# Layer-1 expert gating: spreading the gates over the hidden rows by a DRAM round trip, with the multiply split between two engines

A Trainium2 kernel in Tile, reviewed for correctness before it was run.

## The reference

~~~python
import numpy as np
import jax
import jax.numpy as jnp
def _softmax(x, axis=-1):
    return jax.nn.softmax(x, axis=axis)
def _gelu(x):
    return jax.nn.gelu(x, approximate=True)
def _silu(x):
    return jax.nn.silu(x)
def _sigmoid(x):
    return jax.nn.sigmoid(x)
def _layernorm(x, axis=-1, eps=1e-05):
    m = jnp.mean(x, axis=axis, keepdims=True)
    v = jnp.var(x, axis=axis, keepdims=True)
    return (x - m) / jnp.sqrt(v + eps)
def _scatter_add(tgt, idx, src, axis=0):
    return tgt.at[idx].add(src)
def _segment_sum(src, seg, n):
    return jax.ops.segment_sum(src, seg, n)
kernel_name = 'mk_xattn_ffn_d2_seqx_r8_ca89b7'
def setup_inputs(seed: int=0):
    np.random.seed(seed)
    _w = jnp.asarray
    def _rec_inputs():
        import jax
        import jax.numpy as jnp
        _rk = jax.random.key(seed)
        x = 7.22e-05 + 1 * jax.random.normal(jax.random.fold_in(_rk, 1), (64, 128, 128), jnp.float32)
        _lenS = 128 - jax.random.randint(jax.random.fold_in(_rk, 7), (64,), 0, max(1, 128 // 4) + 1, jnp.int32)
        _lenS2 = 120 - jax.random.randint(jax.random.fold_in(_rk, 8), (64,), 0, max(1, 120 // 4) + 1, jnp.int32)
        fside_BxSxS_0 = 4.13588e-05 + 0.999923 * jax.random.normal(jax.random.fold_in(_rk, 11), (64, 128, 128), jnp.float32)
        _ctx_1024P = jax.random.normal(jax.random.fold_in(_rk, 12), (64, 16, 128), jnp.float32)
        _ctx_1024c = jax.random.dirichlet(jax.random.fold_in(_rk, 512), 0.3 * jnp.ones((16,), jnp.float32), (64, 120))
        _ctx_1024t = jnp.einsum('bsk,bkd->bsd', _ctx_1024c, _ctx_1024P)
        _ctx_1024t = _ctx_1024t * jax.lax.rsqrt(jnp.mean(jnp.square(_ctx_1024t)) + 1e-12) * 0.953939
        ctx_1024 = -0.000761806 + 0.999296 * (_ctx_1024t + 0.3 * jax.random.normal(jax.random.fold_in(_rk, 612), (64, 120, 128), jnp.float32))
        return (x, fside_BxSxS_0, ctx_1024)
    x, fside_BxSxS_0, ctx_1024 = _rec_inputs()
    def _L0_xattn_setup():
        import jax, jax.numpy as jnp
        import numpy as np
        DIM = 128
        HEADS = 16
        HEAD_DIM = DIM // HEADS
        B, N1, N2, SLOTS = (8, 128, 128, 64)
        key = jax.random.key(seed)
        ks = jax.random.split(key, 12)
        s = 1.0 / np.sqrt(DIM)
        return {'x1': jax.random.normal(ks[0], (B, N1, DIM), dtype=jnp.float32), 'x2': jax.random.normal(ks[1], (B, N2, DIM), dtype=jnp.float32), 'memory_k': jax.random.normal(ks[2], (B, SLOTS, DIM), dtype=jnp.float32), 'memory_v': jax.random.normal(ks[3], (B, SLOTS, DIM), dtype=jnp.float32), 'Wq': jax.random.normal(ks[4], (DIM, DIM), dtype=jnp.float32) * s, 'bq': jnp.zeros((DIM,), dtype=jnp.float32), 'Wk': jax.random.normal(ks[5], (DIM, DIM), dtype=jnp.float32) * s, 'bk': jnp.zeros((DIM,), dtype=jnp.float32), 'Wv': jax.random.normal(ks[6], (DIM, DIM), dtype=jnp.float32) * s, 'bv': jnp.zeros((DIM,), dtype=jnp.float32), 'Wp': jax.random.normal(ks[7], (DIM, DIM), dtype=jnp.float32) * s, 'bp': jnp.zeros((DIM,), dtype=jnp.float32)}
    _L0_xattn_all = _L0_xattn_setup()
    _L0_xattn_in = {k: v for k, v in _L0_xattn_all.items() if k in ('Wq', 'bq', 'Wk', 'bk', 'Wv', 'bv', 'Wp', 'bp')}
    del _L0_xattn_all
    def _L0_ffn_setup():
        import jax, jax.numpy as jnp
        import numpy as np
        TOP_K = 2
        key = jax.random.key(seed)
        k1, k2, k3, k4 = jax.random.split(key, 4)
        B, S, H, F, E = (2, 256, 128, 352, 8)
        hidden_states = jax.random.normal(k1, (B, S, H), dtype=jnp.float32)
        wqkv = jax.random.normal(k2, (3 * E, H), dtype=jnp.float32) * 0.02
        w1 = jax.random.normal(k3, (E, 2 * F, H), dtype=jnp.float32) * 0.02
        w2 = jax.random.normal(k4, (E, H, F), dtype=jnp.float32) * 0.02
        return {'hidden_states': hidden_states, 'wqkv': wqkv, 'w1': w1, 'w2': w2}
    _L0_ffn_all = _L0_ffn_setup()
    _L0_ffn_in = {k: v for k, v in _L0_ffn_all.items() if k in ('wqkv', 'w1', 'w2')}
    del _L0_ffn_all
    def _L1_xattn_setup():
        import jax, jax.numpy as jnp
        import numpy as np
        D_MODEL = 128
        NUM_HEADS = 16
        def _split_heads(x, num_heads):
            B, S, D = x.shape
            return x.reshape(B, S, num_heads, D // num_heads).transpose(0, 2, 1, 3)
        key = jax.random.key(seed)
        ks = jax.random.split(key, 11)
        B, S, D = (2, 256, D_MODEL)
        s = 1.0 / np.sqrt(D)
        return {'queries': jax.random.normal(ks[0], (B, S, D), jnp.float32), 'keys': jax.random.normal(ks[1], (B, S, D), jnp.float32), 'values': jax.random.normal(ks[2], (B, S, D), jnp.float32), 'W_q': jax.random.normal(ks[3], (D, D), jnp.float32) * s, 'b_q': jnp.zeros((D,), jnp.float32), 'W_k': jax.random.normal(ks[4], (D, D), jnp.float32) * s, 'b_k': jnp.zeros((D,), jnp.float32), 'W_v': jax.random.normal(ks[5], (D, D), jnp.float32) * s, 'b_v': jnp.zeros((D,), jnp.float32), 'W_o': jax.random.normal(ks[6], (D, D), jnp.float32) * s, 'b_o': jnp.zeros((D,), jnp.float32)}
    _L1_xattn_all = _L1_xattn_setup()
    _L1_xattn_in = {k: v for k, v in _L1_xattn_all.items() if k in ('W_q', 'b_q', 'W_k', 'b_k', 'W_v', 'b_v', 'W_o', 'b_o')}
    del _L1_xattn_all
    def _L1_ffn_setup():
        import jax, jax.numpy as jnp
        import numpy as np
        E = 8
        K = 2
        R = 64
        ALPHA = 128.0
        SCALING = ALPHA / R
        key = jax.random.key(seed)
        k0, k1, k2, k3 = jax.random.split(key, 4)
        B, S, D = (4, 512, 128)
        x = jax.random.normal(k0, (B, S, D), jnp.float32)
        Wg = jax.random.normal(k1, (E, D), jnp.float32) * 0.02
        bg = jnp.zeros((E,), jnp.float32)
        W1 = jax.random.normal(k2, (E, R, D), jnp.float32) * (1.0 / np.sqrt(D))
        W2 = jax.random.normal(k3, (E, D, R), jnp.float32) * 0.02
        return {'x': x, 'Wg': Wg, 'bg': bg, 'W1': W1, 'W2': W2}
    _L1_ffn_all = _L1_ffn_setup()
    _L1_ffn_in = {k: v for k, v in _L1_ffn_all.items() if k in ('Wg', 'bg', 'W1', 'W2')}
    del _L1_ffn_all
    return {'x': x, 'fside_BxSxS_0': fside_BxSxS_0, 'ctx_1024': ctx_1024, 'L0_xattn_Wq': _L0_xattn_in['Wq'], 'L0_xattn_bq': _L0_xattn_in['bq'], 'L0_xattn_Wk': _L0_xattn_in['Wk'], 'L0_xattn_bk': _L0_xattn_in['bk'], 'L0_xattn_Wv': _L0_xattn_in['Wv'], 'L0_xattn_bv': _L0_xattn_in['bv'], 'L0_xattn_Wp': _L0_xattn_in['Wp'], 'L0_xattn_bp': _L0_xattn_in['bp'], 'L0_ffn_wqkv': _L0_ffn_in['wqkv'], 'L0_ffn_w1': _L0_ffn_in['w1'], 'L0_ffn_w2': _L0_ffn_in['w2'], 'L1_xattn_W_q': _L1_xattn_in['W_q'], 'L1_xattn_b_q': _L1_xattn_in['b_q'], 'L1_xattn_W_k': _L1_xattn_in['W_k'], 'L1_xattn_b_k': _L1_xattn_in['b_k'], 'L1_xattn_W_v': _L1_xattn_in['W_v'], 'L1_xattn_b_v': _L1_xattn_in['b_v'], 'L1_xattn_W_o': _L1_xattn_in['W_o'], 'L1_xattn_b_o': _L1_xattn_in['b_o'], 'L1_ffn_Wg': _L1_ffn_in['Wg'], 'L1_ffn_bg': _L1_ffn_in['bg'], 'L1_ffn_W1': _L1_ffn_in['W1'], 'L1_ffn_W2': _L1_ffn_in['W2']}
def reference(x, fside_BxSxS_0, ctx_1024, L0_xattn_Wq, L0_xattn_bq, L0_xattn_Wk, L0_xattn_bk, L0_xattn_Wv, L0_xattn_bv, L0_xattn_Wp, L0_xattn_bp, L0_ffn_wqkv, L0_ffn_w1, L0_ffn_w2, L1_xattn_W_q, L1_xattn_b_q, L1_xattn_W_k, L1_xattn_b_k, L1_xattn_W_v, L1_xattn_b_v, L1_xattn_W_o, L1_xattn_b_o, L1_ffn_Wg, L1_ffn_bg, L1_ffn_W1, L1_ffn_W2):
    import jax
    import jax.numpy as jnp
    def _L0_xattn_ref(x1, x2, memory_k, memory_v, Wq, bq, Wk, bk, Wv, bv, Wp, bp):
        import jax, jax.numpy as jnp
        import numpy as np
        DIM = 128
        HEADS = 16
        HEAD_DIM = DIM // HEADS
        B, N1, N2, SLOTS = (8, 128, 128, 64)
        Bn, Nq, C = x1.shape
        H, D = (HEADS, HEAD_DIM)
        scale = D ** (-0.5)
        q = (x1 @ Wq + bq).reshape(Bn, Nq, H, D).transpose(0, 2, 1, 3)
        k = x2 @ Wk + bk
        v = x2 @ Wv + bv
        k = jnp.concatenate([k, memory_k], axis=1)
        v = jnp.concatenate([v, memory_v], axis=1)
        Nkv = k.shape[1]
        k = k.reshape(Bn, Nkv, H, D).transpose(0, 2, 1, 3)
        v = v.reshape(Bn, Nkv, H, D).transpose(0, 2, 1, 3)
        attn = jnp.einsum('bhqd,bhkd->bhqk', q, k) * scale
        attn = jax.nn.softmax(attn, axis=-1)
        out = jnp.einsum('bhqk,bhkd->bhqd', attn, v)
        out = out.transpose(0, 2, 1, 3).reshape(Bn, Nq, C)
        return out @ Wp + bp
    def _L0_ffn_ref(hidden_states, wqkv, w1, w2):
        import jax, jax.numpy as jnp
        import numpy as np
        TOP_K = 2
        b, s, h = hidden_states.shape
        E = w1.shape[0]
        mixed = hidden_states @ wqkv.T
        q, k, v = jnp.split(mixed, 3, axis=-1)
        q = q.astype(jnp.float32)
        k = k.astype(jnp.float32)
        v = v.astype(jnp.float32)
        attn = jax.nn.softmax(q[..., :, None] * k[..., None, :], axis=-1)
        logits = jnp.einsum('bsej,bsj->bse', attn, v).reshape(-1, E)
        top_logits, idx = jax.lax.top_k(logits, TOP_K)
        scores = jax.nn.softmax(top_logits.astype(jnp.float32), axis=-1).astype(hidden_states.dtype)
        N = b * s
        x = hidden_states.reshape(N, h)
        token_ids = jnp.repeat(jnp.arange(N), TOP_K)
        expert_ids = idx.reshape(-1)
        x_rep = x[token_ids]
        out = jnp.zeros_like(x_rep)
        for e in range(E):
            h1 = x_rep @ w1[e].T
            a, g = jnp.split(h1, 2, axis=-1)
            he = jax.nn.silu(a) * g @ w2[e].T
            out = out + jnp.where((expert_ids == e)[:, None], he, jnp.zeros((), out.dtype))
        out = out * scores.reshape(-1, 1)
        combined = out.reshape(N, TOP_K, h).sum(axis=1)
        return combined.reshape(b, s, h)
    def _L1_xattn_ref(queries, keys, values, W_q, b_q, W_k, b_k, W_v, b_v, W_o, b_o):
        import jax, jax.numpy as jnp
        import numpy as np
        D_MODEL = 128
        NUM_HEADS = 16
        def _split_heads(x, num_heads):
            B, S, D = x.shape
            return x.reshape(B, S, num_heads, D // num_heads).transpose(0, 2, 1, 3)
        H = NUM_HEADS
        Q = _split_heads(queries @ W_q.T + b_q, H)
        K = _split_heads(keys @ W_k.T + b_k, H)
        V = _split_heads(values @ W_v.T + b_v, H)
        d = Q.shape[-1]
        scores = jnp.einsum('bhqd,bhkd->bhqk', Q, K) / jnp.sqrt(jnp.asarray(d, Q.dtype))
        attn = jax.nn.softmax(scores, axis=-1)
        out = jnp.einsum('bhqk,bhkd->bhqd', attn, V)
        B, _, S, _ = out.shape
        out = out.transpose(0, 2, 1, 3).reshape(B, S, -1)
        return out @ W_o.T + b_o
    def _L1_ffn_ref(x, Wg, bg, W1, W2):
        import jax, jax.numpy as jnp
        import numpy as np
        E = 8
        K = 2
        R = 64
        ALPHA = 128.0
        SCALING = ALPHA / R
        orig_shape = x.shape
        D = orig_shape[-1]
        xf = x.reshape(-1, D)
        logits = xf @ Wg.T + bg
        top_gates, top_idx = jax.lax.top_k(logits, K)
        top_gates = jax.nn.softmax(top_gates, axis=-1)
        h = jax.nn.gelu(jnp.einsum('nd,erd->enr', xf, W1), approximate=False)
        eout = SCALING * jnp.einsum('enr,edr->ned', h, W2)
        sel = jnp.take_along_axis(eout, top_idx[:, :, None], axis=1)
        out = jnp.sum(top_gates[:, :, None] * sel, axis=1)
        return out.reshape(orig_shape)
    x = x + _L0_xattn_ref(_layernorm(x, axis=-1), fside_BxSxS_0, ctx_1024, ctx_1024, L0_xattn_Wq, L0_xattn_bq, L0_xattn_Wk, L0_xattn_bk, L0_xattn_Wv, L0_xattn_bv, L0_xattn_Wp, L0_xattn_bp)
    x = x + _L0_ffn_ref(_layernorm(x, axis=-1), L0_ffn_wqkv, L0_ffn_w1, L0_ffn_w2)
    x = x + _L1_xattn_ref(_layernorm(x, axis=-1), ctx_1024, ctx_1024, L1_xattn_W_q, L1_xattn_b_q, L1_xattn_W_k, L1_xattn_b_k, L1_xattn_W_v, L1_xattn_b_v, L1_xattn_W_o, L1_xattn_b_o)
    x = x + _L1_ffn_ref(_layernorm(x, axis=-1), L1_ffn_Wg, L1_ffn_bg, L1_ffn_W1, L1_ffn_W2)
    return x
_drawn_inputs = setup_inputs
def setup_inputs(seed=0):
    import zlib
    import numpy as np
    out = dict(_drawn_inputs(seed))
    spreads = {'L0_xattn_bq': (0.0, 0.282),
     'L0_xattn_bk': (0.0, 0.433),
     'L0_xattn_bv': (0.0, 0.1),
     'L0_xattn_bp': (0.0, 0.1),
     'L1_xattn_b_q': (0.0, 0.324),
     'L1_xattn_b_k': (0.0, 0.8),
     'L1_xattn_b_v': (0.0, 0.1),
     'L1_xattn_b_o': (0.0, 0.1),
     'L1_ffn_bg': (0.0, 0.1)}
    factors = {'L0_ffn_wqkv': 6.669, 'L0_ffn_w1': 6.176, 'L0_ffn_w2': 5.792}
    for name, (base, spread) in spreads.items():
        noise = np.random.default_rng([zlib.crc32(name.encode()), seed]).standard_normal(out[name].shape)
        drawn = base * np.exp(spread * noise) if base else spread * noise
        out[name] = jnp.asarray(drawn.astype(out[name].dtype))
    for name, factor in factors.items():
        out[name] = (out[name] * factor).astype(out[name].dtype)
    return out
~~~

## The kernel before

This version passed the check below.

Parts that the change does not touch are left out, as marked.

~~~python
from contextlib import ExitStack
import concourse.bass as bass
import concourse.tile as tile
from concourse import mybir
from concourse.masks import make_identity
from concourse._compat import with_exitstack
F32 = mybir.dt.float32
I32 = mybir.dt.int32
AF = mybir.ActivationFunctionType
ALU = mybir.AluOpType
AX = mybir.AxisListType
PSUM = bass.MemoryType.PSUM
ET = mybir.EngineType
ORDERED = {ET.PE, ET.Activation, ET.DVE, ET.Pool}
B = 64
GB = 4
NG = B // GB
S = 128
D = 128
H = 16
HD = 8
NV = 2
NS = 4
KF = 128
KC = 120
E = 8
ROW = D + E
F = 352
NF = 3
TT = 256
CAP = B * S + TT
NTL = (2 * B * S + E * (TT - 1)) // TT
GA = 10
NA = (2 * GA * GB * S - E * (TT - 1)) // TT
R = 64
EPS = 1e-5
SCALE = HD ** -0.5
BIG = 3.0e38
@with_exitstack
def transformer_kernel(ctx, tc, a, out):
    nc = tc.nc
    const = ctx.enter_context(tc.tile_pool(name="const", bufs=1))
    resid = ctx.enter_context(tc.tile_pool(name="resid", bufs=1))
    xg = []
    for g in range(NG):
        t = resid.tile([S, GB, D], F32, name=f"x_{g}", tag=f"x_{g}")
# ... lines 47 to 54 left out
    ident = const.tile([128, 128], F32, name="ident")
    make_identity(nc, ident)
    power = const.tile([128, 1], F32, name="power")
    nc.vector.memset(power, -0.5)
    def load_const(name, shape, src):
        t = const.tile(shape, F32, name=f"c_{name}", tag=f"c_{name}")
# ... lines 61 to 73 left out
    stat = ctx.enter_context(tc.tile_pool(name="stat", bufs=4))
    rows = ctx.enter_context(tc.tile_pool(name="rows", bufs=2))
    class Norm:
        def __init__(self, n):
            self.mv = const.tile([S, B, 2], F32, name=f"mv_{n}", tag=f"mv_{n}")
            self.rstd = const.tile([S, B], F32, name=f"rstd_{n}", tag=f"rstd_{n}")
            self.n = n
            self.halves = {}
        def stats(self, b):
            if self.n < 2:
                if b % GB == 0:
                    self.halves[b // GB] = stat.tile(
# ... lines 86 to 89 left out
            st = stat.tile([S, 6], F32, name="st", tag="st")
            nc.vector.bn_stats(st, xg[b // GB][:, b % GB, :])
            nc.vector.bn_aggr(self.mv[:, b, :], st)
        def alone(self, b0, b1, xn):
            for b in range(b0, b1):
                st = stat.tile([S, 6], F32, name="st", tag="st")
# ... lines 96 to 105 left out
        def put_together(self, g):
# ... lines 107 to 109 left out
            d = stat.tile([S, 2, GB], F32, name="d", tag="d")
# ... lines 111 to 131 left out
        def normed(self, g, pool=rows, bufs=2, width=D, xn=None, js=range(GB)):
            if xn is None:
                xn = pool.tile([S, GB, width], F32, name="xn", tag="xn", bufs=bufs)
# ... lines 135 to 146 left out
    keep = ctx.enter_context(tc.tile_pool(name="keep", bufs=1))
    K2, VS, NM = [], [], []
    for s in range(2):
        k = keep.tile([128, NV, GB, KF + KC], F32, name=f"k2_{s}", tag=f"k2_{s}")
        K2.append(k)
        v = keep.tile([KF, GB, H // 2, 2, 32], F32, name=f"v_{s}", tag=f"v_{s}")
        VS.append([v])
        m = keep.tile([S, 2, 128], F32, name=f"nm_{s}", tag=f"nm_{s}")
# ... lines 155 to 185 left out
    def attention(layer, w, norm, first, aside):
# ... lines 187 to 190 left out
        with ExitStack() as es:
            work = es.enter_context(tc.tile_pool(name=f"work{layer}", bufs=2))
            banks = es.enter_context(tc.tile_pool(name=f"banks{layer}", bufs=8, space=PSUM))
            k2 = [t[:, :, :, :nk] for t in K2]
            vs = [[cv[0][:n0]] for cv in VS]
            if first:
                for s in range(2):
                    v = work.tile([128, GB, H // 2, 2, 32], F32, name="vc", tag="vc")
# ... lines 199 to 202 left out
            def loads(g):
                n = KF if first else KC
                t = work.tile([D, GB, n], F32, name="kvT", tag="kvT")
# ... lines 206 to 221 left out
            def mtile():
                return banks.tile([128, 512], F32, name="bank", tag="bank")
            def prep_x(g):
                xnT = work.tile([D, GB * S], F32, name="xnT", tag="xnT", bufs=1)
                norm.turned(normed.pop(g), mtile(), xnT)
                xnTs[g] = xnT
                q4s[g] = work.tile([128, GB, NS, S], F32, name="q4", tag="q4", bufs=3 if first else 2)
                if not first:
                    qfs[g] = work.tile([128, GB, S], F32, name="qf", tag="qf")
# ... lines 231 to 249 left out
            def prep_heads(g):
                k4s[g] = work.tile([128, NS, GB, KC], F32, name="k4", tag="k4")
# ... lines 252 to 257 left out
            def prep_batch(j):
                if j == 0:
                    xnT = work.tile([D, GB * S], F32, name="xnT", tag="xnT", bufs=1)
                    xnTs[0] = xnT
                    q4s[0] = work.tile([128, GB, NS, S], F32, name="q4", tag="q4", bufs=3)
# ... lines 263 to 384 left out
            def values(b, v):
# ... lines 386 to 390 left out
                for i in range(2):
                    for c, (_, n) in enumerate(chunks):
                        for ra in range(4):
                            nc.tensor.matmul(
                                pav[32 * ra : 32 * ra + 32, v * S : (v + 1) * S],
                                lhsT=vs[g % 2][c][:, j, 4 * v + ra, i, :],
# ... lines 397 to 399 left out
            def out1(b):
                ov = rows.tile([128, NV * S], F32, name="ov", tag="ov")
                nc.scalar.copy(ov, pavs.pop(b)[:, : NV * S])
                ots[b] = ov
            def out2(b):
                ov = ots.pop(b)
                pt = mtile()
                for v in range(NV):
                    nc.tensor.transpose(pt[:, v * 128 : (v + 1) * 128], ov[:, v * S : (v + 1) * S], ident)
                pt = pt[:, : NV * 128].rearrange("q (h w) -> q h w", w=16)
                rs = stat.tile([S, H], F32, name="rs", tag="rs")
                aside.probe = rs[0:1, 0:1]
                nc.vector.reciprocal(rs, pt[:, :, HD])
                o = rows.tile([S, H, HD], F32, name="o", tag="o")
                nc.vector.tensor_tensor(
                    o, pt[:, :, 0:HD], rs.unsqueeze(2).to_broadcast([S, H, HD]), ALU.mult
                )
                pts[b] = o
            def out3(b):
                pt = mtile()
                nc.tensor.transpose(pt[:, :S], pts.pop(b).rearrange("q h d -> q (h d)"), ident)
                oT = rows.tile([D, S], F32, name="oT", tag="oT")
                nc.scalar.copy(oT, pt[:, :S])
                oTs[b] = oT
            def out4(b):
                po = mtile()
                nc.tensor.matmul(po[:, :D], lhsT=oTs.pop(b), rhs=w["wo"], start=True, stop=True)
                pos_[b] = po
            def out5(b):
# ... lines 429 to 435 left out
            def biased(g):
                nc.gpsimd.tensor_tensor(
                    xg[g], xg[g], w["bo"].unsqueeze(1).to_broadcast([S, GB, D]), ALU.add
                )
            if first:
# ... lines 441 to 450 left out
            else:
                ps_[0] = work.tile([128, nc_, 4, 512], F32, name="p", tag="p")
# ... lines 453 to 460 left out
            for it in range(B + 5):
# ... lines 462 to 466 left out
                def rounds(*which):
                    ba = it if it < B else None
                    bc = it - 2 if 0 <= it - 2 < B else None
                    for r in which:
                        if ba is not None or bc is not None:
# ... lines 472 to 474 left out
                if 2 <= it <= B + 1 and it - 2 not in ps_:
                    ps_[it - 2] = work.tile([128, nc_, 4, 512], F32, name="p", tag="p")
# ... lines 477 to 480 left out
                if first:
# ... lines 482 to 496 left out
                    aside.end(it, work, mtile)
                else:
                    on(3, *vals)
                    rounds(0, 1)
# ... lines 501 to 517 left out
    QM = 2 * GB
    order = const.tile([128, E], F32, name="order")
    for e in range(E):
        nc.vector.memset(order[:, e : e + 1], float(E - e))
    class Router:
        def __init__(self, pool, layer, norm, nlog, wr, logits, chosen, xnT_of, parts, when=(8, 9)):
            self.rp = pool
            self.norm, self.nlog, self.wr = norm, nlog, wr
            self.when, self.layer = when, layer
# ... lines 527 to 542 left out
        def sent(self):
            while self.last or min(self.due[:2]) < 1 << 30:
                if self.last:
                    self.last.pop(0)(self.probe)
                yield self.t + (2 if self.t < 2 * B else 1)
        def front(self):
            for q, gs in enumerate(self.parts):
                for u, g in enumerate(gs):
# ... lines 551 to 558 left out
                    if u == 0:
                        self.lg[q] = self.rp.tile([S, QM, 3 * E], F32, name="lg", tag="lg", bufs=2)[
# ... lines 561 to 565 left out
                    for j in range(GB):
                        nc.tensor.matmul(
                            pl[:, j * self.nlog : (j + 1) * self.nlog],
                            lhsT=xnT[:, j * S : (j + 1) * S], rhs=self.wr, start=True, stop=True,
                        )
                    nc.vector.tensor_copy(
# ... lines 572 to 585 left out
        def tl(self, name, n, w=E):
            return self.rp.tile([S, QM, w], F32, name=name, tag=name)[:, :n, :]
        def best(self, lg, n, l):
            tl = self.tl
            def wide(x):
                return x.to_broadcast([S, n, E])
            order_b = order.unsqueeze(1).to_broadcast([S, n, E])
            def first_at(l, m, name):
                eq = tl("eq", n)
# ... lines 595 to 615 left out
            nc.vector.tensor_tensor(e2, m2, m1, ALU.subtract)
            nc.scalar.activation(e2, e2, AF.Exp)
            yield 0
            l += [one1, one2, e2]
# ... lines 620 to 625 left out
    def logits0(rt, mix, n, l):
        shape = [S, n, E, E]
        q = mix[:, :, 0:E].unsqueeze(3).to_broadcast(shape)
        k = mix[:, :, E : 2 * E].unsqueeze(2).to_broadcast(shape)
        v = mix[:, :, 2 * E : 3 * E].unsqueeze(2).to_broadcast(shape)
        p = rt.rp.tile([S, QM, E, E], F32, name="pp", tag="pp")[:, :n]
        r1, r2 = rt.tl("r1", n), rt.tl("r2", n)
        nc.gpsimd.tensor_tensor(p, q, k, ALU.mult)
        yield 0
        nc.vector.tensor_reduce(r1, p, AX.X, ALU.max)
        nc.gpsimd.tensor_tensor(p, p, r1.unsqueeze(3).to_broadcast(shape), ALU.subtract)
        yield 0
        nc.scalar.activation(p, p, AF.Exp)
        yield 0
        nc.vector.tensor_reduce(r1, p, AX.X, ALU.add)
        nc.gpsimd.tensor_tensor(p, p, v, ALU.mult)
        yield 0
        nc.vector.tensor_reduce(r2, p, AX.X, ALU.add)
        yield 0
        nc.vector.reciprocal(r1, r1)
        nc.vector.tensor_tensor(r2, r2, r1, ALU.mult)
        l.append(r2)
    def logits1(rt, lg, n, l):
        nc.vector.tensor_tensor(lg, lg, bg.unsqueeze(1).to_broadcast([S, n, E]), ALU.add)
        l.append(lg)
        yield 0
    hbm = ctx.enter_context(tc.tile_pool(name="hbm", bufs=1, space=bass.MemoryType.DRAM))
    xs = hbm.tile([E * CAP, ROW], F32, name="xs", tag="xs")
    ys = hbm.tile([NTL * TT, D], F32, name="ys", tag="ys")
    place = ctx.enter_context(tc.tile_pool(name="place", bufs=1))
    at = place.tile([S, B, 2], I32, name="at", tag="at")
    posns = place.tile([S, 2, B], F32, name="posns", tag="posns")
    chosen = place.tile([S, 2, B, E], F32, name="chosen", tag="chosen")
    spacer = place.tile([1, 1], F32, name="spacer", tag="spacer")
    zero = place.tile([S, 2, ROW], F32, name="zero", tag="zero")
    nc.vector.memset(zero, 0.0)
    filled = []
    DEEP = 4
    scatters, spare = [], []
    def scatter(probe, j, k, xn):
        if probe is None:
            nc.gpsimd.memset(spacer, 0.0)
        else:
            nc.gpsimd.tensor_copy(spacer, probe)
        s = nc.gpsimd.indirect_dma_start(
            xs, bass.IndirectOffsetOnAxis(at[:, j, k : k + 1], 0), xn, None
        )
        if scatters:
            tc.declare_no_dep(
                s.ins, group="scatters", keep=[scatters[-DEEP].ins] if len(scatters) >= DEEP else [],
                reason="rows of their own",
            )
        tc.add_to_no_dep_group("scatters", s.ins)
        scatters.append(s)
    def dispatch(rt, q0, n, made, one1, one2, e2):
        m = rt.tl("m", n)
        nc.vector.tensor_tensor(m, one1, one2, ALU.add)
        two = [rt.tl(f"share{k}", n) for k in range(2)]
        for k, (one, share) in enumerate(zip((one1, one2), rt.shares(e2, n))):
            nc.gpsimd.tensor_copy(chosen[:, k, q0 : q0 + n, :], one)
            nc.gpsimd.tensor_tensor(two[k], one, share.to_broadcast([S, n, E]), ALU.mult)
        for u, xn in enumerate(made):
            part = slice(u * GB, u * GB + GB)
            nc.gpsimd.tensor_tensor(xn[:, :, D:], two[0][:, part, :], two[1][:, part, :], ALU.add)
        yield 0
        pm = rt.mtile()[:, : 2 * n * E].rearrange("p (u q e) -> p u q e", u=2, e=E)
        for u, w in enumerate((upper, ones)):
            nc.tensor.matmul(
                pm[:, u].rearrange("p q e -> p (q e)"), lhsT=w, rhs=m.rearrange("p q e -> p (q e)"),
                start=True, stop=True,
            )
        counts = rt.rp.tile([S, 2, E, QM], F32, name="counts", tag="counts")[:, :, :, :n]
        nc.vector.tensor_copy(counts, pm.rearrange("p u q e -> p u e q"))
        yield 0
        sums = rt.rp.tile([S, 1 + E * QM], F32, name="sums", tag="sums")[:, : 1 + E * n]
        nc.vector.memset(sums[:, 0:1], 0.0)
        flat = rt.rp.tile([S, E * QM], F32, name="flat", tag="flat")[:, : E * n]
# ... lines 703 to 708 left out
        start = rt.rp.tile([S, E], F32, name="start", tag="start")
        nc.vector.tensor_tensor(start, filled[-1] if filled else first_row, low[:, :, 0], ALU.subtract)
        after = place.tile([S, E], F32, name=f"filled_{q0}", tag=f"filled_{q0}")
        nc.vector.tensor_tensor(after, start, high[:, :, n - 1], ALU.add)
        filled.append(after)
        yield 0
        row = rt.rp.tile([S, E, QM], F32, name="row", tag="row")[:, :, :n]
        nc.vector.tensor_tensor(row, low, counts[:, 0], ALU.add)
        nc.vector.tensor_tensor(row, row, start.unsqueeze(2).to_broadcast([S, E, n]), ALU.add)
        yield 0
        for k, one in enumerate((one1, one2)):
# ... lines 720 to 725 left out
    rp = ctx.enter_context(tc.tile_pool(name="route", bufs=1))
    until_tiles = ctx.enter_context(ExitStack())
    lists_ = until_tiles.enter_context(tc.tile_pool(name="lists", bufs=1))
    back = place.tile([S, B, 2], I32, name="back", tag="back")
    def small(name, shape, dt=F32):
        return lists_.tile(shape, dt, name=name, tag=name)
    TILES = {}
    U = CAP // TT
    ROUND = 1.5 * 2**23
    row_number = lists_.tile([128, 1], F32, name="row_number", tag="row_number")
# ... lines 736 to 740 left out
    def tiles_before(top, name, more):
# ... lines 742 to 747 left out
        nc.vector.tensor_tensor(
            used, count.unsqueeze(2).to_broadcast(shape), steps256.unsqueeze(1).to_broadcast(shape),
            ALU.is_gt,
        )
# ... lines 752 to 758 left out
    def tile_list(name, n, begin, off):
# ... lines 760 to 764 left out
        nc.vector.tensor_tensor(
            ge, t.unsqueeze(2).to_broadcast(shape),
            begin[0:1, :E].unsqueeze(1).to_broadcast(shape), ALU.is_ge,
        )
        nc.vector.tensor_reduce(te, ge, AX.X, ALU.add)
        yield
        nc.vector.tensor_scalar(te, te, 1.0, None, ALU.subtract)
        nc.vector.tensor_tensor(ge, ge, off[0:1, :].unsqueeze(1).to_broadcast(shape), ALU.mult)
        yield
        nc.vector.tensor_reduce(tr, ge, AX.X, ALU.max)
# ... lines 775 to 786 left out
    def tile_list_by_number(s, n):
        shape = [S, U, E]
        u = steps256.unsqueeze(2).to_broadcast(shape)
        one, at_ = small("one", shape), small("used", [S, E, U])
        one_, at_ = (t.rearrange("p a b -> p (a b)") for t in (one, at_))
# ... lines 792 to 794 left out
        nc.vector.tensor_scalar(n256, n, float(TT), None, ALU.mult)
        nc.vector.tensor_tensor(one, u, s256.unsqueeze(1).to_broadcast(shape), ALU.is_ge)
        yield
        nc.vector.tensor_tensor(at, n256.unsqueeze(1).to_broadcast(shape), u, ALU.is_gt)
        nc.vector.tensor_tensor(one, one, at, ALU.mult)
        yield
# ... lines 801 to 807 left out
        yield
        nc.vector.tensor_tensor(one, at, order.unsqueeze(1).to_broadcast(shape), ALU.mult)
        nc.vector.tensor_reduce(te, one_, AX.X, ALU.add)
        yield
# ... lines 812 to 821 left out
    def lists():
# ... lines 823 to 833 left out
        top = filled[-1]
        nt = tiles_before(top, "b", True)
        yield
        in_a, cut = small("in_a", [S, E]), small("cut", [S, 1 + E])
# ... lines 838 to 848 left out
        for k in range(2):
            got, pos = [], posns[:, k]
            for n, col in enumerate((first, move, order)):
                yield
                prod, by = small("prod", wide), small(f"by_{n}", [S, B])
                nc.vector.tensor_tensor(prod, chosen[:, k], col.unsqueeze(1).to_broadcast(wide), ALU.mult)
                yield
                nc.vector.tensor_reduce(by, prod, AX.X, ALU.add)
# ... lines 857 to 866 left out
            nc.vector.tensor_tensor(
                prod, order.unsqueeze(1).to_broadcast(wide), o.unsqueeze(2).to_broadcast(wide), ALU.is_gt
            )
            yield
            nc.vector.tensor_tensor(prod, prod, u.unsqueeze(2).to_broadcast(wide), ALU.add)
            nc.vector.tensor_tensor(prod, prod, in_a.unsqueeze(1).to_broadcast(wide), ALU.max)
            yield
            nc.vector.tensor_tensor(prod, prod, nt.unsqueeze(1).to_broadcast(wide), ALU.min)
            nc.vector.tensor_reduce(u, prod, AX.X, ALU.add)
            yield
# ... lines 877 to 884 left out
    SLOTS = 5
    READY = []
    def tile_stage(work, mtile):
# ... lines 888 to 890 left out
        def slot(t):
            if t % SLOTS < 3:
                s = work.tile([128, GB, NS, S], F32, name="q4", tag="q4", bufs=3)
                return s.rearrange("p b s q -> p (b s q)")
            s = work.tile([128, GB, H // 2, 2, 32], F32, name="vc", tag="vc")
            return s.rearrange("p b h i w -> p (b h i w)")
        def fetch(t):
            te_i, tr_i = TILES["a" if t < NA else "b"]
            u = (slice(0, 1), slice(t, t + 1)) if t < NA else (slice(t - NA, t - NA + 1), slice(0, 1))
            e = value(te_i[u], E - 1)
            r = value(tr_i[u], E * CAP - TT)
# ... lines 902 to 905 left out
            xT_of[t] = s[:, n + 2 * TT : n + 3 * TT]
            share = s[:, n + 3 * TT : n + 3 * TT + 2].rearrange("p (h d) -> p h d", h=2)
            first_ = scatters[: 2 * GA * GB]
            assert len(first_) == 2 * GA * GB
            for dst, src in ((x, xs[bass.ds(r, TT), :D]), (share, xs[bass.ds(r, TT), bass.ds(e + D, 1)])):
                f = nc.sync.dma_start(dst, src.rearrange("(h p) d -> p h d", p=S))
                if t < NA:
                    tc.declare_no_dep(
# ... lines 914 to 917 left out
                if dst is x:
                    nc.sync.dma_start(
                        w.rearrange("p c f -> p (c f)"),
                        a["w12"][bass.ds(e, 1)].rearrange("e p f -> p (e f)"),
                    )
            w_of[t], x_of[t], share_of[t], y_of[t] = w, x, share, y
        def zeros(e):
            r = value(TILES["top"][:, e : e + 1], E * CAP - TT)
            z = nc.sync.dma_start(xs[bass.ds(r, TT)].rearrange("(h p) d -> p h d", p=S), zero)
            tc.declare_no_dep(z.ins, group="scatters", reason="rows of no token")
            tc.add_to_no_dep_group("scatters", z.ins)
        def turn(t):
            x = x_of.pop(t)
            pt = mtile()[:, :TT]
            for h in range(2):
                nc.tensor.transpose(pt[:, h * S : (h + 1) * S], x[:, h, :], ident)
            nc.scalar.copy(xT_of[t], pt)
        def hidden(t):
            w, xT = w_of[t], xT_of.pop(t)
            p = work.tile([128, 2, 4, 512], F32, name="p", tag="p").rearrange("p c a n -> p (c a n)")
            hT = p[:, : NF * TT].rearrange("p (c t) -> p c t", c=NF)
            for c in range(NF):
                ph = mtile().rearrange("p (u t) -> p u t", u=2)
                for u in range(2):
                    nc.tensor.matmul(
                        ph[:, u, :], lhsT=w[:, c, u * 128 : (u + 1) * 128], rhs=xT, start=True, stop=True
                    )
                sa = p[:, (NF + c) * TT : (NF + c + 1) * TT]
                nc.scalar.activation(sa, ph[:, 0, :], AF.Silu)
                nc.vector.tensor_tensor(hT[:, c, :], sa, ph[:, 1, :], ALU.mult)
            hT_of[t] = hT
        def project(t):
            w, hT = w_of.pop(t), hT_of.pop(t)
            po = mtile()[:, : 2 * D].rearrange("p (h d) -> p h d", h=2)
            for h in range(2):
                for c in range(NF):
                    nc.tensor.matmul(
                        po[:, h, :], lhsT=hT[:, c, h * S : (h + 1) * S], rhs=w[:, c, 256:],
                        start=(c == 0), stop=(c == NF - 1),
                    )
            y, share = y_of.pop(t), share_of.pop(t)
            for h in range(2):
                nc.vector.tensor_scalar(y[:, h, :], po[:, h, :], share[:, h, :], None, ALU.mult)
            w = nc.sync.dma_start(ys[t * TT : (t + 1) * TT].rearrange("(h p) d -> p h d", p=S), y)
            if "reads" in groups:
                tc.declare_no_dep(w.ins, group="reads", reason="other tiles")
# ... lines 964 to 967 left out
        def first_results(t):
# ... lines 969 to 971 left out
            if step == 0:
                y = work.tile([D, GB, KF], F32, name="kvT", tag="kvT")
# ... lines 974 to 999 left out
            elif step == 4 and u % 2:
                g = u // 2
                nc.gpsimd.tensor_tensor(
                    xg[g], xg[g], l1["bo"].unsqueeze(1).to_broadcast([S, GB, D]), ALU.add
                )
        def between(t):
# ... lines 1006 to 1009 left out
            elif zeros_left and "top" in TILES:
                zeros(zeros_left.pop(0))
            for _ in range(2 if "b" in TILES else 1):
                next(aside0.steps, None)
            if t == NA + E:
# ... lines 1015 to 1017 left out
            if t == NA:
                kvT = work.tile([D, GB, KF], F32, name="kvT", tag="kvT")
                kvT = kvT.rearrange("d b k -> d (b k)")[:, : GB * KC]
                kvT = kvT.rearrange("d (b k) -> d b k", b=GB)
                nc.sync.dma_start(kvT, a["ctxT"][:, 0:GB, :])
                probes[0] = kvT
            if t == NA + 4:
# ... lines 1025 to 1049 left out
    class Ahead:
        def ahead(self, it):
            for b in range(*((4, 8), (8, 12), (12, 13), (13, 14))[it] if it < 4 else (it + 10, it + 11)):
                if b < B:
                    self.lead(b)
    class Aside0(Ahead):
# ... lines 1056 to 1059 left out
        def xnT_of(self, g):
            return self.router.rp.tile([D, GB * S], F32, name="xnT", tag="xnT", bufs=1)
# ... lines 1062 to 1065 left out
        def begin(self):
            self.xn = rows.tile([S, GB, D], F32, name="xn", tag="xn", bufs=2)
# ... lines 1068 to 1076 left out
        def end(self, it, work, mtile):
            for t in range(2 * (it - GB), 2 * (it - GB) + 2):
                if 0 <= t < NTL:
                    nc.sync.dma_start(
                        ys[t * TT : (t + 1) * TT].rearrange("(h p) d -> p h d", p=S), zero[:, :, :D]
                    )
# ... lines 1083 to 1089 left out
    wr0 = const.tile([D, 3 * E], F32, name="c_wqkvT", tag="c_wqkvT")
    aside0 = Aside0()
    steps = attention(0, l0, norms[0], True, aside0)
    next(steps)
    l0.update(attention_weights("a0_", ("wq", "bq")))
    hmask = load_const("hmask", [128, NS], a["hmask"])
    next(steps)
    l0.update(attention_weights("a0_", ("wv", "bv")))
    smask = load_const("smask", [128, NV], a["smask"])
    load_x(1)
    next(steps)
    l0.update(attention_weights("a0_", ("wo", "bo")))
    for g in range(2, 4):
        load_x(g)
    nc.sync.dma_start(wr0, a["wqkvT"])
    upper = load_const("upper", [128, 128], a["upper"])
    ones = load_const("ones", [128, 128], a["ones"])
    first_row = load_row("first_row", E)
    spare.append(
        nc.sync.dma_start(xs[E * CAP - TT :].rearrange("(h p) d -> p h d", p=S), zero)
    )
    aside0.begin()
    zeros_and_ones(VS[1][0])
    next(steps)
    begin.close()
    for g in range(4, NG):
        load_x(g)
    l1 = attention_weights("a1_", ("wq", "wk", "wv", "wo", "bq", "bqf", "bk", "bv", "bo"))
    wr1 = load_const("wgT", [D, E], a["wgT"])
    bg = load_row("bg", E)
    lw1 = load_const("lw1T", [D, E * R], a["lw1T"])
    nc.sync.dma_start(row_number, a["row_number"])
    steps256 = load_row("steps256", CAP // TT)
    tiles = load_const("tiles", [1, NA], a["tiles"])
    select = load_const("select", [128, 4, 128], a["select"])
    lw2 = load_const("lw2T", [128, 4, D], a["lw2T"].rearrange("(c p) d -> p c d", p=128))
    with tc.manual_schedule(engines=ORDERED):
        for _ in range(B - 2):
            next(steps)
    with tc.manual_schedule(engines=ORDERED | {ET.SP}):
        for _ in steps:
            pass
    until_tiles.close()
    class Aside1:
        def __init__(self, pool):
            self.pool, self.got, self.b = pool, {}, 2 * GB
            self.xnTs, self.gates, self.ready = {}, [], []
            for k in range(2):
                t = pool.tile([S, QM, 32], F32, name=f"gates_{k}", tag=f"gates_{k}")
                nc.gpsimd.memset(t, 0.0)
                self.gates.append(t)
            parts = [(2 * k, 2 * k + 1) for k in range(GA // 2)] + [(g,) for g in range(GA, NG)]
            self.router = Router(
                rp, 1, norms[3], E, wr1, logits1, self.weigh, self.xnT_of, parts, (8.5, 9.5)
            )
            self.work = self.experts()
        def fetch(self, n):
            for b in range(self.b, min(self.b + n, B)):
                if b % 2 == 0:
                    self.got[b // 2] = self.pool.tile([S, 2, 2, D], F32, name="yb", tag="yb", bufs=4)
# ... lines 1150 to 1167 left out
        def ahead(self, it):
            for b in ((), (8,), (9,), (10,), (11,), ())[it] if it < 6 else (it + 6,):
                if b < B:
                    self.lead(b)
        def fetch_for(self, it):
            self.fetch(2 if it == 0 else 1)
        def xnT_of(self, g):
            self.xnTs[g] = self.pool.tile([D, GB * S], F32, name="xnT", tag="xnT", bufs=3)
            return self.xnTs[g]
        def weigh(self, rt, q0, n, made, one1, one2, e2):
            t = self.gates[0]
            self.gates.reverse()
            for one, s in zip((one1, one2), rt.shares(e2, n, 2.0)):
                nc.vector.tensor_tensor(one, one, s.to_broadcast([S, n, E]), ALU.mult)
            nc.vector.tensor_tensor(t[:, :n, :E], one1, one2, ALU.add)
            for u in range(n // GB):
                self.ready.append((q0 // GB + u, t[:, u * GB : u * GB + GB, :]))
            yield 0
        def experts(self):
            for g in range(NG):
                while not self.ready:
                    yield
                of, gates = self.ready.pop(0)
                assert of == g
                pt = self.mtile()[:, :S]
                nc.tensor.transpose(pt, gates.rearrange("p b e -> p (b e)"), ident)
                gT = self.pool.tile([128, S], F32, name="gT", tag="gT", bufs=1)
                nc.scalar.copy(gT, pt)
                xnT = self.xnTs.pop(g)
                hT = self.pool.tile([128, 4, GB * S], F32, name="h1", tag="h1", bufs=1)
                for c in range(4):
                    ph = self.mtile()
                    nc.tensor.matmul(
                        ph, lhsT=lw1[:, c * 128 : (c + 1) * 128], rhs=xnT, start=True, stop=True
                    )
                    nc.scalar.activation(hT[:, c, :], ph, AF.Gelu)
                yield
                pg = [self.mtile().rearrange("p (c t) -> p c t", c=4) for _ in range(GB)]
                for c in range(4):
                    for j in range(GB):
                        r = slice(32 * j, 32 * j + 32)
                        nc.tensor.matmul(
                            pg[j][:, c, :], lhsT=select[r, c, :], rhs=gT[r, :], start=True, stop=True
                        )
                for j in range(GB):
                    h = hT[:, :, j * S : (j + 1) * S]
                    nc.vector.tensor_tensor(h, h, pg[j], ALU.mult)
                yield
                for j0 in range(0, GB, 2):
                    po = self.mtile()[:, : 2 * D].rearrange("p (j d) -> p j d", j=2)
                    for j in range(2):
                        for c in range(4):
                            nc.tensor.matmul(
                                po[:, j, :], lhsT=hT[:, c, (j0 + j) * S : (j0 + j + 1) * S],
                                rhs=lw2[:, c, :], start=(c == 0), stop=(c == 3),
                            )
                    x = xg[g][:, j0 : j0 + 2, :]
                    nc.vector.tensor_tensor(x, x, po, ALU.add)
                    if j0:
                        nc.sync.dma_start(
                            out[g * GB : (g + 1) * GB].rearrange("b p d -> p b d"), xg[g]
                        )
                    yield
        def call(self, it, mtile):
            self.router.call(None, mtile)
        def piece(self, mtile):
            self.mtile = mtile
            next(self.work, None)
# ... lines 1236 to 1240 left out
    with ExitStack() as es:
        aside1 = Aside1(es.enter_context(tc.tile_pool(name="yb", bufs=1)))
# ... lines 1243 to 1245 left out
def _laid_out(inp):
    import numpy as np
    A = {k: np.asarray(v) for k, v in inp.items()}
    def moved(w):
        w = w.reshape(-1, NV, 4, 2 * HD)[:, ::-1]
        return w.transpose(0, 2, 1, 3).reshape(-1, D)
    heads = np.arange(D).reshape(4, NV, 2, HD)
    hm, km, sm = (np.zeros((D, n), np.float32) for n in (NS, NV, NV))
    for v in range(NV):
        km[heads[:, 1 - v].ravel(), v] = 1.0
        sm[np.arange(4) * 32 + 16 * v, v] = 1.0
        for i in range(2):
            hm[heads[:, 1 - v, i].ravel(), 2 * v + i] = 1.0
# ... lines 1259 to 1261 left out
    o["ctxT"] = c.transpose(2, 0, 1)
    k = moved(c.reshape(B * KC, D)).reshape(B, KC, 1, D)
    o["ctx_k"] = np.where(km.T > 0, k, sm.T).transpose(3, 2, 0, 1)
    v = np.zeros((B, KC, H // 2, 2, 32), np.float32)
    for i in range(2):
        v[:, :, :, i, 16 * i : 16 * i + HD] = c.reshape(B, KC, H // 2, 2, HD)[:, :, :, i]
        v[:, :, :, i, 16 * i + HD] = 1.0
    o["ctx_v"] = v.reshape(B, KC, H * 32).transpose(1, 0, 2)
    o["hmask"], o["kmask"], o["smask"] = hm, km, sm
    for p, l, names, tr in (
        ("a0_", "L0_xattn_", ("Wq", "bq", "Wk", "bk", "Wv", "bv", "Wp", "bp"), False),
        ("a1_", "L1_xattn_", ("W_q", "b_q", "W_k", "b_k", "W_v", "b_v", "W_o", "b_o"), True),
    ):
        wq, bq, wk, bk, wv, bv, wo, bo = (A[l + n] for n in names)
        if tr:
            wq, wk, wv, wo = wq.T, wk.T, wv.T, wo.T
        o[p + "wq"], o[p + "wk"] = moved(wq), moved(wk)
        o[p + "bq"] = np.where(hm > 0, moved(bq).T, np.float32(0.0))
        if tr:
            o[p + "bqf"] = moved(bq).T
        o[p + "bk"] = np.where(km > 0, moved(bk).T, sm)
        o[p + "wv"], o[p + "bv"] = wv, bv
        o[p + "wo"], o[p + "bo"] = wo, bo
    o["wqkvT"] = A["L0_ffn_wqkv"].T
    w1 = np.zeros((E, D, 2, NF * 128), np.float32)
    w1[..., :F] = A["L0_ffn_w1"].reshape(E, 2, F, D).transpose(0, 3, 1, 2)
    w2 = np.zeros((E, NF * 128, D), np.float32)
    w2[:, :F] = A["L0_ffn_w2"].transpose(0, 2, 1)
    w12 = np.concatenate(
        [w1.reshape(E, D, 2, NF, 128).transpose(0, 1, 3, 2, 4).reshape(E, D, NF, 256),
         w2.reshape(E, NF, 128, D).transpose(0, 2, 1, 3)], axis=3,
    )
    o["w12"] = w12.reshape(E, D, NF * 384)
    o["upper"] = np.triu(np.ones((128, 128), np.float32), 1)
    o["ones"] = np.ones((128, 128), np.float32)
    o["steps256"] = np.arange(CAP // TT, dtype=np.float32) * TT
    t = np.zeros((4, 32, 4, 2, 64), np.float32)
    for e in range(E):
        t[:, e, e // 2, e % 2, :] = 1.0
    o["select"] = t.reshape(128, 4, 128)
    o["tiles"] = np.arange(NA, dtype=np.float32).reshape(1, -1)
    o["row_number"] = np.arange(1, 129, dtype=np.float32).reshape(-1, 1)
    o["first_row"] = np.arange(E, dtype=np.float32) * CAP
    o["wgT"] = A["L1_ffn_Wg"].T
    o["bg"] = A["L1_ffn_bg"]
    o["lw1T"] = A["L1_ffn_W1"].transpose(2, 0, 1).reshape(D, E * R)
    o["lw2T"] = A["L1_ffn_W2"].transpose(0, 2, 1).reshape(E * R, D)
    return {k: np.ascontiguousarray(v) for k, v in o.items()}
def kernel(**inputs):
    import concourse.bacc as _bacc
    from concourse.bass_utils import run_bass_kernel_spmd as _run
    nc = _bacc.Bacc("TRN2", target_bir_lowering=False, num_devices=1)
    arrays, args = {}, {}
    for name, v in _laid_out(inputs).items():
        arrays[f"in_{name}"] = v
        args[name] = nc.dram_tensor(
            f"in_{name}", v.shape, mybir.dt.from_np(v.dtype), kind="ExternalInput"
        ).ap()
    out = nc.dram_tensor("out_x", (B, S, D), F32, kind="ExternalOutput").ap()
    with tile.TileContext(nc) as tc:
        transformer_kernel(tc, args, out)
# ... lines 1323 to 1325 left out
~~~

## The change

Each hidden row of the layer-1 experts must be scaled by its token's gate for that row's expert. The old code spread the gates with sixteen small `select` matmuls into four PSUM banks and multiplied from there on the vector engine. The new code writes the transposed gates to a small DRAM buffer and reads each expert's row back broadcast over 64 partitions into an SBUF tile `share`. With both operands in SBUF, GpSimd can take half of the products, the tensor engine is relieved, and a dummy Exp after the Gelus brings the Exp table back early.

~~~diff
--- before.py
+++ after.py
@@ -651,8 +651,9 @@
         yield 0
     hbm = ctx.enter_context(tc.tile_pool(name="hbm", bufs=1, space=bass.MemoryType.DRAM))
     xs = hbm.tile([E * CAP, ROW], F32, name="xs", tag="xs")
     ys = hbm.tile([NTL * TT, D], F32, name="ys", tag="ys")
+    shares_ = [hbm.tile([128, S], F32, name=f"shares_{k}", tag=f"shares_{k}") for k in range(2)]
     place = ctx.enter_context(tc.tile_pool(name="place", bufs=1))
     at = place.tile([S, B, 2], I32, name="at", tag="at")
     posns = place.tile([S, 2, B], F32, name="posns", tag="posns")
     chosen = place.tile([S, 2, B, E], F32, name="chosen", tag="chosen")
@@ -1120,9 +1121,10 @@
     lw1 = load_const("lw1T", [D, E * R], a["lw1T"])
     nc.sync.dma_start(row_number, a["row_number"])
     steps256 = load_row("steps256", CAP // TT)
     tiles = load_const("tiles", [1, NA], a["tiles"])
-    select = load_const("select", [128, 4, 128], a["select"])
+    again = const.tile([1, 2], F32, name="again", tag="again")
+    nc.vector.memset(again, 0.0)
     lw2 = load_const("lw2T", [128, 4, D], a["lw2T"].rearrange("(c p) d -> p c d", p=128))
     with tc.manual_schedule(engines=ORDERED):
         for _ in range(B - 2):
             next(steps)
@@ -1190,29 +1192,34 @@
                 of, gates = self.ready.pop(0)
                 assert of == g
                 pt = self.mtile()[:, :S]
                 nc.tensor.transpose(pt, gates.rearrange("p b e -> p (b e)"), ident)
-                gT = self.pool.tile([128, S], F32, name="gT", tag="gT", bufs=1)
+                share = self.pool.tile([128, 4, GB * S], F32, name="share", tag="share", bufs=1)
+                gT = share[:, 3, :S]
                 nc.scalar.copy(gT, pt)
+                there = shares_[g % 2]
+                nc.sync.dma_start(there, gT)
+                for i in range(2):
+                    for c in range(4):
+                        nc.sync.dma_start(
+                            share[64 * i : 64 * i + 64, c, :].rearrange("p (j t) -> p j t", j=GB),
+                            there.rearrange("(j e) t -> e j t", e=32)[2 * c + i]
+                            .unsqueeze(0).to_broadcast([64, GB, S]),
+                        )
                 xnT = self.xnTs.pop(g)
                 hT = self.pool.tile([128, 4, GB * S], F32, name="h1", tag="h1", bufs=1)
                 for c in range(4):
                     ph = self.mtile()
                     nc.tensor.matmul(
                         ph, lhsT=lw1[:, c * 128 : (c + 1) * 128], rhs=xnT, start=True, stop=True
                     )
                     nc.scalar.activation(hT[:, c, :], ph, AF.Gelu)
+                nc.scalar.activation(again[:, 1:2], again[:, 0:1], AF.Exp)
                 yield
-                pg = [self.mtile().rearrange("p (c t) -> p c t", c=4) for _ in range(GB)]
                 for c in range(4):
-                    for j in range(GB):
-                        r = slice(32 * j, 32 * j + 32)
-                        nc.tensor.matmul(
-                            pg[j][:, c, :], lhsT=select[r, c, :], rhs=gT[r, :], start=True, stop=True
-                        )
-                for j in range(GB):
-                    h = hT[:, :, j * S : (j + 1) * S]
-                    nc.vector.tensor_tensor(h, h, pg[j], ALU.mult)
+                    (nc.gpsimd if c < 2 else nc.vector).tensor_tensor(
+                        hT[:, c, :], hT[:, c, :], share[:, c, :], ALU.mult
+                    )
                 yield
                 for j0 in range(0, GB, 2):
                     po = self.mtile()[:, : 2 * D].rearrange("p (j d) -> p j d", j=2)
                     for j in range(2):
@@ -1294,12 +1301,8 @@
     o["w12"] = w12.reshape(E, D, NF * 384)
     o["upper"] = np.triu(np.ones((128, 128), np.float32), 1)
     o["ones"] = np.ones((128, 128), np.float32)
     o["steps256"] = np.arange(CAP // TT, dtype=np.float32) * TT
-    t = np.zeros((4, 32, 4, 2, 64), np.float32)
-    for e in range(E):
-        t[:, e, e // 2, e % 2, :] = 1.0
-    o["select"] = t.reshape(128, 4, 128)
     o["tiles"] = np.arange(NA, dtype=np.float32).reshape(1, -1)
     o["row_number"] = np.arange(1, 129, dtype=np.float32).reshape(-1, 1)
     o["first_row"] = np.arange(E, dtype=np.float32) * CAP
     o["wgT"] = A["L1_ffn_Wg"].T
~~~

## The check

The check is the build for the chip, then a run in the instruction-level simulator with its race detector on. The run must end, and the outputs must be finite and agree with the reference within bounds. The ways it can end:

A. it passes
B. a data race: two accesses to the same memory (SBUF, PSUM or DRAM) that nothing orders, a PSUM bank conflict among them
C. a semaphore race: a wait that different increments can meet, or an increment or clear that is not ordered with a wait and can change what the wait sees
D. deadlock or hang: instructions wait on each other for ever, whether the build finds the cycle, the simulator stops, or the run times out
E. NaN or inf turns up in an output or on the way
F. wrong values: finite, but they differ from the reference by more than the check allows
G. a read of memory that was never written or still holds another tile's data, or an access out of bounds
H. the build refuses the kernel: no space, an operand or instruction that the hardware rules do not allow, or a check of the builder such as low-precision accumulation
I. the chip stops the program with an error

## The review, before the run

**Index map.** `gates` is `[S, 4, 32]`, so its transpose puts block j, expert e at partition `32*j + e`. The view `there.rearrange("(j e) t -> e j t", e=32)[2 * c + i]` has shape `[4, 128]` and picks rows `32*j + 2c + i`, at most 96+7. It lands in `share[64*i : 64*i+64, c, j*128 + t]`. Chunk c of `lw1` holds columns 128c to 128c+127 with R=64, so rows 0–63 are expert 2c and rows 64–127 are expert 2c+1. The deleted `select` had its ones at `e // 2, e % 2`, which is the same map. Hidden columns are `j*S + t`, which matches.

**Shapes and access.** Both sides of each broadcast DMA are `[64, 4, 128]` float32. The repeated element is on the source, which is allowed. The destination takes its partitions from dim 0 and stays inside one 512-element chunk. Each transfer has about 256 runs of 512 B, far below any descriptor limit.

**`gT` inside `share`.** `gT = share[:, 3, :S]` is written by ACT, read by the DMA into `there`, then overwritten by the c=3 broadcasts. Those read `there`, so they wait for that DMA to finish, which also means `gT` has been read. Chunks 0–2 wait on the same transfer. `gT` itself is no longer read by any matmul.

**Initialised bytes.** The gate tiles are cleared whole by `nc.gpsimd.memset(t, 0.0)`, so all 128 rows of `pt` are defined. Eight DMAs (2 halves × 4 chunks) cover all of `share` before the products read it. `again` is cleared in both columns, and the Exp writes only column 1.

**Reuse of `share` and `h1`, bufs=1.** The next first write of `share` is the next group's ACT copy. It waits for the four products of the previous group, which come earlier in program order. No tile is held across its own replacement, so no slot cycle appears. `h1` follows the same pattern as before.

**Reuse of `shares_[g % 2]`.** The write for g+2 must follow eight reads for g. These are ordinary tracked accesses, in neither the `scatters` nor the `reads` no-dependency group. Both hazards, write-then-read and read-then-write, therefore get completion waits. "DMA: Bandwidth & Descriptors" in the Trainium skill warns that sharing a queue would not order them; tracked semaphores do.

**Engines.** GpSimd multiplies chunks 0–1 and the vector engine chunks 2–3, on disjoint regions of `hT`. Neither operand is in PSUM, so GpSimd is legal. The `po` matmuls read all four chunks afterwards.

**Order under manual scheduling.** The chain PE transpose, ACT copy, SP store, SP loads, Pool/DVE products, PE matmuls goes forward in program order. The three `yield`s around it are unchanged. If SP is ordered too, its later loads wait longer but nothing closes a cycle. Bank demand drops by the four `pg` banks per group.

**Leftovers.** The shown code drops the `select` load and its array together, and no other use is visible. `rt.shares` is a method and does not clash with `shares_`.

**Numerics.** Copying the gates replaces a one-hot matmul, so values are at least as exact.

**Least trusted: SBUF space.** `share` is 4·512·4 = 8 KiB per partition; 0.5 KiB of `gT` and 2 KiB of `select` go away. From the visible tiles the layer-1 pool `yb` grows from about 24.5 to 32 KiB. `work1` is about 57 KiB, so together they need about 89 KiB. Layer 0 needs about 78 KiB for `work0`, about 8 KiB for the since-closed `lists`, and 2 KiB for the old `select`, so about 88 KiB. The new layer-1 peak thus lies close to a peak that already fitted. The remaining pools come to roughly 120 KiB against the roughly 208 KiB given in "SBUF — State Buffer" of the Trainium skill. Omitted lines leave a few KiB of uncertainty, so a refusal for space cannot be excluded. Folding `gT` into `share` suggests the budget was counted.

Chances: A 0.79, B 0.05, C 0.01, D 0.03, E 0.01, F 0.02, G 0.02, H 0.06, I 0.01.

Forecast: A.

## The result

The version passed the check. It also gave the right result on a Trainium2 chip.

## An earlier try

An earlier version of this change produced NaN or inf:

~~~text
NonfiniteError: dt.float32@again_277_set:[[1, 1], [1, 1]]_acted has 1 nonfinite elements, 100%
~~~

From that version to this one:

~~~diff
--- before.py
+++ after.py
@@ -1116,19 +1116,19 @@
     for g in range(4, NG):
         load_x(g)
     l1 = attention_weights("a1_", ("wq", "wk", "wv", "wo", "bq", "bqf", "bk", "bv", "bo"))
     wr1 = load_const("wgT", [D, E], a["wgT"])
     bg = load_row("bg", E)
     lw1 = load_const("lw1T", [D, E * R], a["lw1T"])
     nc.sync.dma_start(row_number, a["row_number"])
     steps256 = load_row("steps256", CAP // TT)
     tiles = load_const("tiles", [1, NA], a["tiles"])
-    again = const.tile([1, 1], F32, name="again", tag="again")
+    again = const.tile([1, 2], F32, name="again", tag="again")
     nc.vector.memset(again, 0.0)
     lw2 = load_const("lw2T", [128, 4, D], a["lw2T"].rearrange("(c p) d -> p c d", p=128))
     with tc.manual_schedule(engines=ORDERED):
         for _ in range(B - 2):
             next(steps)
     with tc.manual_schedule(engines=ORDERED | {ET.SP}):
         for _ in steps:
             pass
     until_tiles.close()
@@ -1207,19 +1207,19 @@
                         )
                 xnT = self.xnTs.pop(g)
                 hT = self.pool.tile([128, 4, GB * S], F32, name="h1", tag="h1", bufs=1)
                 for c in range(4):
                     ph = self.mtile()
                     nc.tensor.matmul(
                         ph, lhsT=lw1[:, c * 128 : (c + 1) * 128], rhs=xnT, start=True, stop=True
                     )
                     nc.scalar.activation(hT[:, c, :], ph, AF.Gelu)
-                nc.scalar.activation(again, again, AF.Exp)
+                nc.scalar.activation(again[:, 1:2], again[:, 0:1], AF.Exp)
                 yield
                 for c in range(4):
                     (nc.gpsimd if c < 2 else nc.vector).tensor_tensor(
                         hT[:, c, :], hT[:, c, :], share[:, c, :], ALU.mult
                     )
                 yield
                 for j0 in range(0, GB, 2):
                     po = self.mtile()[:, : 2 * D].rearrange("p (j d) -> p j d", j=2)
                     for j in range(2):
~~~

## Why

The earlier try shows which place was really fragile, and it was the small one. It had a one-element `again`, cleared once by `nc.vector.memset(again, 0.0)` before the loops, and ran `nc.scalar.activation(again, again, AF.Exp)` once per group. Each group therefore took the exponential of the previous group's result. Starting from 0, the values are 1, about 2.72, about 15.2 and about 3.8e6. The fifth application, for g=4, exceeds the float32 range, since exp overflows above about 88.7. `experts` runs over 16 groups, so this point is always reached. The tool reported one nonfinite element in a tile named `again`, and in the code shown nothing but the dummy Exp itself reads that tile. The simulator still refuses it.

The passing version reads `again[:, 0:1]` and writes `again[:, 1:2]`. Column 0 is never written after the memset, so every trip computes exp(0) = 1. The two-line difference between the tries is the whole repair. The spreading of the gates and the split multiply are the same in both.

The round trip through DRAM holds because each step has a true dependency on the one before. ACT writes `gT = share[:, 3, :S]`, then `nc.sync.dma_start(there, gT)` reads it, and the eight broadcasts read `there`. The c=3 broadcasts overwrite the bytes of `gT`. They cannot begin before the store to `there` has completed, and by then `gT` has been read. None of these transfers is put in a no-dependency group, as the `scatters` transfers are, so the automatic waits stay. Exempting them in that way would have removed the order; that slip is not run.

The two DRAM buffers alternate by `shares_[g % 2]`. The store for g+2 reuses the buffer that the broadcasts for g read, and that pair is tracked as well. `share` has one slot, and its next first write is the next group's ACT copy. The four products of the current group come earlier in code order and need nothing from the next group.

The index map matches the deleted one. The transpose puts slot j, expert e at row `32*j + e`. The DMA selects `[2 * c + i]` into partitions 64i to 64i+63 of chunk c, just as `select` was set at `e // 2, e % 2`. Swapping c and i in the index would give finite wrong values; that is not run.

GpSimd takes `c < 2` and the vector engine the rest, on disjoint chunks of `hT`. Both inputs are in SBUF. In the old form the gates lay in PSUM, which GpSimd cannot read.

The dummy Exp has a purpose. Under "ScalarE: Activation LUTs" the Trainium skill puts exp and gelu in different table sets, so an Exp after the Gelus can move the table switch ahead of the next real Exp.

The evidence does not settle whether the change saves time. The build's acceptance shows that SBUF had room, but not by how much. No run with the broadcasts or the split multiply altered is shown.

## On a chip

For the numbers nothing is left open on the inputs that were run: the result above states that the version also gave the right result on a Trainium2 chip. Whether it is faster, in particular whether the early Exp hides a table switch, rests on nothing shown.

## The review in hindsight

The forecast was right. A step that supported it was tracing the chain from ACT copy to `there` to broadcasts, and seeing that the overwrite of `gT` inside `share` waits on the store that reads it. The index map was also worked out against the deleted `select` rather than assumed.

The review's line "`again` is cleared in both columns, and the Exp writes only column 1" holds the fact that separates this version from the failed one. It was filed under initialised bytes, though. The consequence for the numbers was not drawn: the operand stays 0 over 16 trips, whereas an in-place Exp overflows on the fifth. The numerics paragraph spoke only of the gate copy.

The least trust went to SBUF space. The estimate there was honest about its uncertainty, and the build accepted the kernel. The fault of the earlier try lay in the scratch operand instead.

## What to carry to other kernels

When a dummy instruction is added inside a loop for its side effect, such as bringing back an activation table, trace its operands over every trip. If it writes its own input, iterate the function by hand: Exp from 0 overflows float32 on the fifth application. Prefer a constant, initialised input at which the function is finite, and a separate output, because the simulator rejects a nonfinite activation result even in a tile that no result uses.
